# A change to a kernel

A Trainium2 kernel in raw Bass. Each change is traced through the code before it is run; then its result is given, and at the end why.

## The inputs

From the reference program:

~~~python
kernel_name = 'mk_audio_tower_d1_tok_audfeat512_r4_6028d5'
~~~

The reference program's inputs, by name, type and shape:

~~~text
x: float32 [8, 375, 128]
L0_tok_W: float32 [128, 640]
L0_tok_b: float32 [128]
L0_tok_gamma: float32 [128]
L0_tok_beta: float32 [128]
L0_attn_in_proj_w: float32 [512, 128]
L0_attn_x_proj_w: float32 [33, 256]
L0_attn_dt_w: float32 [256, 1]
L0_attn_dt_b: float32 [256]
L0_attn_conv_w: float32 [256, 1, 3]
L0_attn_conv_b: float32 [256]
L0_attn_A_log: float32 [256, 16]
L0_attn_D_param: float32 [256]
L0_attn_out_w: float32 [128, 256]
L0_attn_ln_g: float32 [256]
L0_attn_ln_b: float32 [256]
L0_ffn_w1: float32 [64, 128, 256]
L0_ffn_b1: float32 [64, 256]
L0_ffn_w2: float32 [64, 256, 128]
L0_ffn_b2: float32 [64, 128]
L0_ffn_router_w: float32 [128, 64]
L0_ffn_router_b: float32 [64]
~~~

## The kernel

This version passes the check below. Parts that the changes do not touch are left out, as marked.

~~~python
import math
from contextlib import ExitStack
import numpy as np
import concourse.bass as bass
from concourse import mybir
F32 = mybir.dt.float32
F16 = mybir.dt.float16
BF16 = mybir.dt.bfloat16
ALU = mybir.AluOpType
ACT = mybir.ActivationFunctionType
AX = mybir.AxisListType
P = 128
SEQS, FRAMES, DIM = 8, 375, 128
TAPS = 5
T = FRAMES - TAPS + 1
TOKENS = SEQS * T
INNER, HALVES = 256, 2
STATES = 16
EXPERTS, HIDDEN, TOPK = 64, 256, 42
EPS = 1e-5
BIAS = 32
# ... lines 22 to 26 left out
PASSES = 6
WIDE = -(-TOKENS // PASSES)
PAD = PASSES * WIDE - TOKENS
FULL_TILES = WIDE // P
PART = WIDE - FULL_TILES * P
# ... lines 32 to 35 left out
GROUP = 8
GROUPS = EXPERTS // GROUP
# ... lines 38 to 40 left out
EARLY = 2
TOWER_IN = 16 * 13
FIRST_IN = 16 * 5
XSCALE, WSCALE = 16.0, 16.0
CSCALE = 1024.0
# ... lines 46 to 53 left out
def done(turn):
    return turn + 1 + BIAS
def build(nc, x, tok_w, tok_b, gamma, beta, in_w, xproj_w, dt_w, dt_b, conv_w, conv_b, a_log, d_par,
          out_w, ln_g, ln_b, w1, b1, w2, b2, router_w, router_b, out):
    with ExitStack() as kept:
        def keep(name, shape, dt=F32):
            return kept.enter_context(nc.sbuf_tensor(name, shape, dt))
        hT = keep("hT", [P, TOKENS + PAD])
        ident = keep("ident", [P, P])
# ... lines 63 to 65 left out
        comb = keep("comb", [P, TOKENS + PAD], F16)
# ... lines 67 to 138 left out
def clear(nc, sems):
    nums = sorted(s.num for s in sems)
    first = nums[0]
    for at, num in enumerate(nums):
        if at + 1 == len(nums) or nums[at + 1] != num + 1:
            nc.gpsimd.sem_clear(range(first, num + 1))
            first = nums[min(at + 1, len(nums) - 1)]
    nc.all_engine_barrier()
def whole(nc, hT, ident, ones_ln, x_hi, x_lo, comb, consts, early, setup, dt_row, tower_in,
          loaded, first_in, w1, w2, out, begin):
    sems = []
    with ExitStack() as ctx:
# ... lines 151 to 155 left out
        def bank(name, shape=(P, 512)):
# ... lines 157 to 160 left out
        vec, rb, out_gT, out_bias, rw_neg, ones_row, ones_inner, eps, root_at, ln_scale, b2_hi, b2_lo, sel = (
# ... lines 162 to 203 left out
        yb, cen2, sq2 = (sb(n, [P, HALVES, T]) for n in ("yb", "cen2", "sq2"))
        yz, yn = yb, cen2
        rs2, cen3, sq3, rs3, xn3, lnv, step_2, r0_2, r0sq_2 = (
# ... lines 207 to 209 left out
        top, ssum, srec, wsum, wrec = (sb(n, [P, 3]) for n in ("top", "ssum", "srec", "wsum", "wrec"))
# ... lines 211 to 221 left out
        BUFS = 4
        W_GROUP = 4 * GROUP_COLS
        w_all = late("w_all", [P, GROUPS * W_GROUP], F16)
        m = [late(f"m{i}", [P, HALVES, WIDE]) for i in range(BUFS)]
        m_hi = [late(f"m_hi{i}", [P, HALVES, WIDE], F16) for i in range(BUFS)]
        m_lo = [late(f"m_lo{i}", [P, HALVES, WIDE], F16) for i in range(BUFS)]
        o_T = late("o_T", [P, WIDE])
        o_rows = late("o_rows", [P, FULL_TILES + 1, P])
        pair = [bank(f"pair{i}", (P, 2 * 512)) for i in range(2)]
        ysum = [bank(f"ysum{i}") for i in range(HALVES)]
# ... lines 232 to 240 stand in the diff
        z_bank, xp_bank, out_bank = post[:, HALVES * P:2 * HALVES * P], ysum[0], ysum[1]
        first_mean = [conv[0], conv[2]]
        first_x = [[conv[1], conv[3]], [ysum[0], ysum[1]]]
        first_z = [[conv[0], post], [post, pre]]
# ... lines 245 to 247 left out
        def sem(name):
            sems.append(ctx.enter_context(nc.semaphore(name)))
            return sems[-1]
        x_in = [sem(f"x_in{i}") for i in range(4)]
        w_in, vecs_in = sem("w_in"), sem("vecs_in")
        ident_ready, ones_ready = sem("ident_ready"), sem("ones_ready")
        flipped, flip_copied = sem("flipped"), sem("flip_copied")
        conv_ready, conv_out, stats_ready = sem("conv_ready"), sem("conv_out"), sem("stats_ready")
        bn_vector, bn_scalar = sem("bn_vector"), sem("bn_scalar")
        MOMENTS, VEPS, BN_PRODUCT, BN_STEP, BN_RSTD, BN_GAIN = range(1, 7)
        BN_LN, BN_R0, BN_R0SQ = range(1, 4)
        scaled, normed = sem("scaled"), sem("normed")
        xp_zeroed, pick_made, pick_ready = (sem(n) for n in ("xp_zeroed", "pick_made", "pick_ready"))
        tap_rows_ready, rw_ready = sem("tap_rows_ready"), sem("rw_ready")
        eps_ready, waited = sem("eps_ready"), sem("waited")
        zero_ready, a_capped_ready, a_exp_ready, a_neg_ready = (
            sem(n) for n in ("zero_ready", "a_capped_ready", "a_exp_ready", "a_neg_ready"))
        in_flipped, xp_flipped, out_flipped = sem("in_flipped"), sem("xp_flipped"), sem("out_flipped")
        in_copied, xp_copied, out_copied = sem("in_copied"), sem("xp_copied"), sem("out_copied")
        bias_summed, bias_ready = sem("bias_summed"), sem("bias_ready")
        pe_events = {n: sem(n) for n in (
# ... lines 269 to 271 left out
        act_events = {n: sem(n) for n in (
# ... lines 273 to 276 left out
        dve_events = {n: sem(n) for n in (
# ... lines 278 to 286 left out
        ev = {**pe_events, **act_events, **dve_events, **pool_events, **sp_events}
        def tokens(buf, b, at=0, n=T, parts=slice(0, P)):
# ... lines 289 to 297 left out
        def rsqrt_scalar(act, i, b, var):
# ... lines 299 to 302 left out
            if i == 3:
                act.activation(r0[i][:], lnv[:], ACT.Exp, scale=-0.5, bias=ln_scale[:]).then_inc(ev[f"r0_steps{i}"], 1)
            else:
                act.activation(r0[i][:], lnv[:], ACT.Exp, scale=-0.5).then_inc(ev[f"r0_steps{i}"], 1)
# ... lines 307 to 309 left out
        def rsqrt_vector(dve, i, b, var):
            dve.wait_ge(ev[f"r0_squared{i}"], done(b))
            dve.wait_ge(ev[f"rs{i}_ready"], done(b - 1))
            dve.scalar_tensor_tensor(out=step[i][:], in0=var, scalar=EPS, in1=r0sq[i][:],
                                     op0=ALU.add, op1=ALU.mult).then_inc(ev[f"vr_ready{i}"], 1)
        def newton_step(act, i, b):
            act.wait_ge(ev[f"vr_ready{i}"], done(b))
            act.activation(step[i][:], step[i][:], ACT.Identity, scale=-0.5, bias=root_at[:]).then_inc(ev[f"step_ready{i}"], 1)
        def make_root(eng, i, b, free, at):
            eng.wait_ge(ev[f"step_ready{i}"], done(b))
            eng.wait_ge(ev[free], at)
            eng.tensor_tensor(rs[i][:], step[i][:], r0[i][:], ALU.mult).then_inc(ev[f"rs{i}_ready"], 1)
        WHEN = {
# ... lines 323 to 326 left out
            "z_in1": 29, "raw3": 31, "silu": 31, "sum_up": 5, "gate": 4, "mean2": 6, "center2": 8, "sq2": 9,
            "var2": 8, "rsqrt2_scalar": 10, "rsqrt2_vector": 12, "newton2": 12, "root2": 11, "norm2": 12, "out_proj": 14, "residual": 17,
            "mean3": 15, "center3": 19, "sq3": 17, "var3": 19, "rsqrt3_scalar": 20, "rsqrt3_vector": 23, "newton3": 23, "root3": 24,
            "norm3": 24, "logits": 26, "x_high": 28, "x_low": 30, "top": 29, "exp": 26, "probs": 30, "exp_again": 29,
            "drop1": 31, "drop2": 32, "drop3": 33, "weights": 34, "cw_high": 33, "cw_low": 32, "comb_flip": 33, "comb_out": 34,
# ... lines 332 to 345 stand in the diff
            bank = in_bank(b)
            if hit(at, "mean1"):
                pe.wait_ge(normed, b + 1)
                if b == 2:
# ... lines 350 to 352 left out
                pe.matmul(bank[:, 0:T], ones_ln[:], tokens(hT, b), start=True, stop=True).then_inc(ev["mean1"], 1)
            if hit(at, "var1"):
                pe.wait_ge(ev["sq1_ready"], done(b))
                pe.matmul(bank[:, 0:T], ones_ln[:], sq1[:], start=True, stop=True).then_inc(ev["var1"], 1)
# ... lines 357 to 365 left out
            for h in range(HALVES):
                if hit(at, f"z_in{h}"):
                    pe.wait_ge(ev["raw_ready"], done(4 * b + 1 + h))
                    pe.matmul(bank[:, 0:T], z_T[:, h, :], xn1[:, 1:T + 1], start=True, stop=True).then_inc(ev["z_ready"], 1)
# ... lines 370 to 388 left out
        def in_scalar(act, b, at):
            bank = in_bank(b)
# ... lines 391 to 455 left out
        def in_vector(dve, b, at):
            bank = in_bank(b)
# ... lines 458 to 504 left out
            eng.tensor_tensor(yz[:], yb[:], zg[b % 3][:], ALU.mult).then_inc(ev["gated"], 1)
# ... lines 506 to 532 left out
        def sum_states(pe, b, s):
# ... lines 534 to 541 left out
            last.then_inc(ev["summed"], 1)
            if s == NS - 1:
                pe.wait_ge(ev["summed"], done(n))
# ... lines 545 to 556 left out
        def decays(act, b, s):
# ... lines 558 to 561 left out
            for h in range(HALVES):
                last = act.activation(dA[s % DEEP][:, h, 1:T], delta[q][:, h, 1:T], ACT.Exp, scale=a_neg[:, h, s:s + 1])
            last.then_inc(ev["dA_ready"], 1)
        def early_scalar(act, b, at):
            if hit(at, "early_high") and b < EARLY * SPLITS:
                if b == 0:
                    act.wait_ge(out_copied, 2)
                    act.wait_ge(bias_ready, 1)
# ... lines 570 to 577 stand in the diff
                grp, layer, i = b // SPLITS, b % SPLITS // 2, b % 2
                pool.wait_ge(early_scaled, b + 1)
                pool.tensor_tensor(split_part(1, grp, layer, i), staged(layer, i), split_part(0, grp, layer, i), ALU.subtract
                                   ).then_inc(early_lo, 1)
        def scan_scalar(act, b, s, beside):
            if s + AHEAD < NS:
                decays(act, b, s + AHEAD)
            elif b + 1 < SEQS:
# ... lines 586 to 593 left out
        def scan_vector(dve, b, s, beside):
# ... lines 595 to 600 left out
            dve.tensor_tensor(by_half, dx[q][:], by_half, ALU.mult).then_inc(ev["bx_ready"], 1)
# ... lines 602 to 610 left out
        def scan_gpsimd(pool, b, s, beside):
# ... lines 612 to 614 left out
            pool.wait_ge(ev[f"c_in{s % DEEP}"], 16 * (NS // DEEP * b + s // DEEP + 1) + BIAS)
            pool.wait_ge(ev["summed"], done(n - HC_DEEP))
# ... lines 617 to 619 left out
        def post_tensor(pe, b, at, when=WHEN):
            if hit(at, "mean2", when):
                pe.wait_ge(ev["gated"], done(b))
                if b == 0:
                    pe.wait_ge(ev["raw_ready"], done(4 * 2 + 3))
                pe.wait_ge(ev["comb_ready"], done(b - 1))
                for h in range(HALVES):
                    last = pe.matmul(post[:, 0:T], ones_inner[:], yz[:, h, :], start=(h == 0), stop=(h == 1))
                last.then_inc(ev["mean2"], 1)
            if hit(at, "var2", when):
                pe.wait_ge(ev["sq2_ready"], done(b))
                for h in range(HALVES):
                    last = pe.matmul(post[:, 0:T], ones_inner[:], sq2[:, h, :], start=(h == 0), stop=(h == 1))
                last.then_inc(ev["var2"], 1)
            if hit(at, "out_proj", when):
                pe.wait_ge(ev["yn_ready"], done(b))
                for h in range(HALVES):
                    last = pe.matmul(post[:, 0:T], out_gT[:, h, :], yn[:, h, :], start=(h == 0), stop=(h == 1))
                last.then_inc(ev["proj_ready"], 1)
            if hit(at, "mean3", when):
                pe.wait_ge(ev["h_ready"], done(b))
                pe.matmul(post[:, 0:T], ones_ln[:], tokens(hT, b), start=True, stop=True).then_inc(ev["mean3"], 1)
            if hit(at, "var3", when):
                pe.wait_ge(ev["sq3_ready"], done(b))
                pe.matmul(post[:, 0:T], ones_ln[:], sq3[:], start=True, stop=True).then_inc(ev["var3"], 1)
            if hit(at, "logits", when):
                pe.wait_ge(ev["xn3_ready"], done(b))
                for i, at in enumerate(ROUTE_AT):
                    pe.matmul(post[:, i * EXPERTS:(i + 1) * EXPERTS], xn3[:, at:at + P], rw_neg[:], start=True, stop=False)
                    last = pe.matmul(post[:, i * EXPERTS:(i + 1) * EXPERTS], ones_row[:], rb[:], start=False, stop=True)
                last.then_inc(ev["logits_ready"], 1)
            if hit(at, "comb_flip", when):
                pe.wait_ge(ev["cw_ready"], done(b))
                for i, at in enumerate(ROUTE_AT):
                    last = pe.transpose(post[:, at:at + P], cw[:, i, :, :].rearrange("p a e -> p (a e)"), ident[:])
                last.then_inc(ev["comb_flipped"], 1)
        def post_scalar(act, b, at, when=WHEN):
# ... lines 657 to 703 left out
        def post_vector(dve, b, at, when=WHEN):
# ... lines 705 to 752 left out
            if hit(at, "weights", when):
# ... lines 754 to 762 left out
                dve.scalar_tensor_tensor(out=cw[:, :, 0, :], in0=wm[:], scalar=CSCALE, in1=over_experts(wrec[:]),
                                         op0=ALU.mult, op1=ALU.mult).then_inc(ev["cw_big_ready"], 1)
        def post_gpsimd(pool, b, at, when=WHEN):
            if hit(at, "gate", when):
                make_gate(pool, b)
            if hit(at, "root2", when):
                make_root(pool, 2, b, "yn_ready", done(b - 1))
            if hit(at, "norm2", when):
                make_norm2(pool, b)
            if hit(at, "root3", when):
                make_root(pool, 3, b, "xn3_ready", done(b - 1))
            if hit(at, "norm3", when):
                make_norm3(pool, b)
            if hit(at, "x_low", when):
                pool.wait_ge(ev["xhi_ready"], done(b))
                pool.tensor_tensor(tokens(x_lo, b), xn3[:], tokens(x_hi, b), ALU.subtract).then_inc(ev["xlo_ready"], 1)
            if hit(at, "cw_low", when):
                pool.wait_ge(ev["cw_hi_ready"], done(b))
                pool.tensor_tensor(cw[:, :, 1, :], cw[:, :, 0, :], cw_hi[:], ALU.subtract).then_inc(ev["cw_ready"], 1)
        def steps(eng, in_stage, dt_stage, scan_stage, post_stage, b, early_stage=None):
            for s in range(NS):
                def beside(half):
# ... lines 785 to 797 left out
                    if b + 2 < SEQS:
                        in_stage(eng, b + 2, at)
                    if early_stage:
                        early_stage(eng, b, at)
                scan_stage(eng, b, s, beside)
# ... lines 803 to 810 stand in the diff
                eng.sem_inc(ev[name], BIAS + UNUSED.get(name, 0))
        def first_center(dve, b, cen):
            dve.wait_ge(ev["mean1"], done(b))
            dve.tensor_tensor(cen, tokens(hT, b), first_mean[b][:, 0:T], ALU.subtract).then_inc(ev["cen1_ready"], 1)
        def first_rsqrt_scalar(act, b, r0, r0sq):
# ... lines 816 to 818 left out
            act.activation(r0[:], lnv[:], ACT.Exp, scale=-0.5).then_inc(ev["r0_steps1"], 1)
            act.wait_ge(ev["r0_steps1"], done(2 * b + 1))
            act.activation(r0sq[:], r0[:], ACT.Square).then_inc(ev["r0_squared1"], 1)
        def first_norm(dve, b, cen, r0, r0sq, step, rs, xn):
            dve.wait_ge(ev["r0_squared1"], done(b))
            dve.scalar_tensor_tensor(out=step[:], in0=first_mean[b][:, 0:T], scalar=EPS, in1=r0sq[:],
                                     op0=ALU.add, op1=ALU.mult).then_inc(ev["vr_ready1"], 1)
            dve.wait_ge(ev["vr_ready1"], done(b))
            dve.scalar_tensor_tensor(out=rs[:], in0=step[:], scalar=-3.0, in1=r0[:],
                                     op0=ALU.add, op1=ALU.mult).then_inc(ev["rs1_ready"], 1)
            dve.wait_ge(ev["rs1_ready"], done(b))
            dve.scalar_tensor_tensor(out=xn[:, 1:T + 1], in0=cen, scalar=-0.5, in1=rs[:],
                                     op0=ALU.mult, op1=ALU.mult).then_inc(ev["xn1_ready"], 1)
# ... lines 832 to 841 left out
            last.then_inc(ev["xc_ready"], 1)
        def first_silu_z(act, b):
            for h in range(HALVES):
                act.wait_ge(ev["z_ready"], done(2 * b + h))
# ... lines 846 to 852 stand in the diff
        b2_hi_ready, b2_ready = sem("b2_hi_ready"), sem("b2_ready")
        up_ready = [sem(f"up{h}_ready") for h in range(HALVES)]
        cast_ready, gelu_done, m_ready = sem("cast_ready"), sem("gelu_done"), sem("m_ready")
        hi_ready, down_done = sem("hi_ready"), sem("down_done")
        lo_ready = {"dve": sem("dve_lo_ready"), "pool": sem("pool_lo_ready")}
        o_ready, o_flipped, rows_ready, stored = (
# ... lines 859 to 864 stand in the diff
        LAYERS = 2
        SPLITS = 2 * LAYERS
        def weight(part, layer, grp, j, h):
            return w_all[:, bass.ds(W_GROUP * grp + (2 * part + layer) * GROUP_COLS + (HALVES * j + h) * P, P)]
        def span(buf, b):
            return buf[:, bass.ds(b * WIDE, WIDE)]
        def wait_lo(eng, group, j):
            who = LO_ON[j % GROUP]
            per = LO_ON.count(who)
            eng.wait_ge(lo_ready[who], done(per * group + LO_ON[:j].count(who)))
        def wait_split(pe, grp, count):
            if grp < EARLY:
# ... lines 877 to 944 stand in the diff
                act.wait_ge(up_ready[h], done(n))
                act.activation(m[j % BUFS][:, h, :], up_bank[j % 2][h][:, 0:WIDE], ACT.Gelu, scale=1 / (XSCALE * WSCALE),
                               bias=b1_T[:, bass.ds(BLOCKS * grp + HALVES * j + h, 1)]).then_inc(gelu_done, 1)
        def high(act, n, j):
# ... lines 949 to 966 stand in the diff
                high(act, n, GROUP - 1)
        def staged(layer, i):
            return stage[i][:].rearrange("p (c k) -> p k c", k=BLOCKS) if layer == 0 else stage[i][:]
        def split_part(part, grp, layer, i):
            at = W_GROUP * grp + (2 * part + layer) * GROUP_COLS
# ... lines 972 to 1054 stand in the diff
        X_GROUPS, W_GROUPS = -(-ROW_TILES // 4), -(-TAPS // 4)
        LOAD_TILES = [(0, 4), (4, 12), (12, ROW_TILES - 1)]
        block = ctx.enter_context(nc.Block())
        @block.sync
        def _(sp):
            start(sp, sp_events)
            sp.dma_start(wrow[:], tok_w).then_inc(w_in, 16)
            for i, (a, z) in enumerate(LOAD_TILES):
# ... lines 1063 to 1067 left out
            for dst, src, into in later_loads:
                sp.dma_start(dst, src).then_inc(into, 16)
            def load(g, layer, i):
# ... lines 1071 to 1073 left out
                else:
                    sp.wait_ge(split_lo, at - 1 - EARLY * SPLITS)
                sp.dma_start(*weight_load(stage, w1, w2, g, layer, i)).then_inc(stage_in[i], 16)
            for b in range(SEQS):
# ... lines 1078 to 1080 left out
                sp.wait_ge(ev["c_stored"], 16 * (b + 1) + BIAS)
                for s in range(NS):
                    n = NS * b + s
                    sp.wait_ge(ev["hc_ready"], done(n - DEEP))
                    sp.dma_start(cs[s % DEEP][:], c_rows[q][s:s + 1, :].broadcast_to([P, T])).then_inc(ev[f"c_in{s % DEEP}"], 16)
# ... lines 1086 to 1088 left out
            sp.sem_inc(stored, BIAS)
# ... lines 1090 to 1092 left out
            def store(b, last_rows):
                sp.wait_ge(rows_ready, done(b))
                sp.dma_start(out_tokens[bass.ds(b * WIDE, FULL_TILES * P), :].rearrange("(n p) d -> p n d", p=P),
                             o_rows[:, 0:FULL_TILES, :]).then_inc(stored, 16)
# ... lines 1097 to 1103 left out
        def _(pool):
            start(pool, pool_events)
            pool.memset(ident[:], 0.0).then_inc(ident_ready, 1)
# ... lines 1107 to 1134 left out
            for i in range(2):
                pool.wait_ge(sel_made, i + 1)
                pool.affine_select(out=sel_raw[:], in_=sel_raw[:], compare_op=ALU.not_equal, fill=SELSCALE,
                                   base=-(EXPERTS - 1) - EXPERTS * i, pattern=[[1, EXPERTS]], channel_multiplier=1
                                   ).then_inc(sel_made, 1)
            pool.wait_ge(sel_made, 3)
            UNITS = P // GROUP
            for a, z in ((0, GROUP), (GROUP, EXPERTS)):
                pool.tensor_copy(sel[:, a * UNITS:z * UNITS].rearrange("p (e r) -> p e r", r=UNITS),
                                 sel_raw[:, a:z].unsqueeze(2).broadcast_to([P, z - a, UNITS])).then_inc(sel_ready, 1)
            for buf in (x_hi, x_lo, comb, hT):
# ... lines 1146 to 1152 stand in the diff
            start(pe, pe_events)
            for sm in (*up_ready, cast_ready, down_done, o_flipped):
                pe.sem_inc(sm, BIAS)
            pe.wait_ge(ident_ready, 2)
            pe.wait_ge(w_in, 16)
            for g in range(W_GROUPS):
                for k in range(4 * g, min(4 * g + 4, TAPS)):
                    last = pe.transpose(flip[g % 2][:, k % 4, :], wrow[:, k * DIM:(k + 1) * DIM], ident[:])
# ... lines 1161 to 1199 left out
            for b in range(2):
                pe.wait_ge(normed, b + 1)
                pe.matmul(first_mean[b][:, 0:T], ones_ln[:], tokens(hT, b), start=True, stop=True).then_inc(ev["mean1"], 1)
# ... lines 1203 to 1232 left out
                cast_states(pe, 0, st)
            run(pe, in_tensor, dt_tensor, scan_tensor, post_tensor)
            pe.wait_ge(sel_ready, 2)
            pe.wait_ge(b2_ready, 1)
            pe.wait_ge(padded, 4)
# ... lines 1238 to 1251 stand in the diff
        def _(act):
            start(act, act_events)
            for sm in (gelu_done, hi_ready, rows_ready):
                act.sem_inc(sm, BIAS)
            act.preload_act_table_set("natural_log_exp_and_others")
            for g in range(W_GROUPS):
                n = min(4, TAPS - 4 * g)
                act.wait_ge(flipped, g + 1)
                act.copy(wT[:, 4 * g:4 * g + n, :], flip[g % 2][:, 0:n, :]).then_inc(flip_copied, 1)
# ... lines 1261 to 1276 left out
            act.activation(bn_r0[:], bn_log[:], ACT.Exp, scale=-0.5).then_inc(bn_scalar, 1)
# ... lines 1278 to 1288 left out
            act.copy(z_T[:], z_bank.rearrange("p (n e) -> p n e", e=P)).then_inc(in_copied, 1)
# ... lines 1290 to 1297 left out
            act.wait_ge(first_in, FIRST_IN)
            act.copy(b2_hi[:], b2_in[:]).then_inc(b2_hi_ready, 1)
# ... lines 1300 to 1307 left out
            dt_scalar(act, 0, "dt_exp")
            dt_scalar(act, 0, "dt_rec")
            dt_scalar(act, 0, "dt_squares")
            act.wait_ge(a_neg_ready, 1)
# ... lines 1312 to 1327 stand in the diff
            for sm in (m_ready, lo_ready["dve"], o_ready):
                dve.sem_inc(sm, BIAS)
            dve.memset(xp_T[:], 0.0).then_inc(xp_zeroed, 1)
            for b in range(SEQS):
                if b == 5:
                    dve.wait_ge(tower_in, TOWER_IN)
                    for i in range(3):
                        for h in range(HALVES):
                            last = dve.tensor_scalar(tap_rows[:, i, h, :], in_rows[:, h, :], taps[:, h, i:i + 1], None, ALU.mult)
                    last.then_inc(tap_rows_ready, 1)
                    dve.tensor_scalar(a_capped[:], a_raw[:], A_LOG_CAP, None, ALU.min).then_inc(a_capped_ready, 1)
                    dve.tensor_scalar(rw_neg[:], rw[:], -1 / XSCALE, None, ALU.mult).then_inc(rw_ready, 1)
                dve.wait_ge(conv_out, b + 1)
                dve.bn_stats(stats[:, b, :], hT[:, b * T:(b + 1) * T]).then_inc(stats_ready, 1)
            dve.wait_ge(stats_ready, SEQS)
            dve.bn_aggr(mv[:], stats[:].rearrange("p b s -> p (b s)")).then_inc(bn_vector, 1)
            dve.wait_ge(bn_vector, MOMENTS)
            dve.tensor_scalar(veps[:], mv[:, 1:2], EPS, None, ALU.add).then_inc(bn_vector, 1)
            dve.wait_ge(bn_scalar, BN_R0SQ)
            dve.wait_ge(bn_vector, VEPS)
            dve.tensor_tensor(bn_step[:], bn_r0sq[:], veps[:], ALU.mult).then_inc(bn_vector, 1)
            dve.wait_ge(bn_vector, BN_PRODUCT)
            dve.tensor_scalar(bn_step[:], bn_step[:], -0.5, 1.5, ALU.mult, ALU.add).then_inc(bn_vector, 1)
            dve.wait_ge(bn_vector, BN_STEP)
            dve.tensor_tensor(rstd[:], bn_step[:], bn_r0[:], ALU.mult).then_inc(bn_vector, 1)
            dve.wait_ge(bn_vector, BN_RSTD)
            dve.wait_ge(vecs_in, 48)
            dve.tensor_tensor(gain[:], rstd[:], vecs[:, 1:2], ALU.mult).then_inc(bn_vector, 1)
            dve.wait_ge(bn_vector, BN_GAIN)
            def scale_bn(b):
                at = hT[:, b * T:(b + 1) * T]
                dve.tensor_scalar(at, at, mv[:, 0:1], gain[:, 0:1], ALU.subtract, ALU.mult).then_inc(scaled, 1)
# ... lines 1360 to 1382 left out
            dve.tensor_scalar(a_neg[:], a_exp[:], -1.0, None, ALU.mult).then_inc(a_neg_ready, 1)
# ... lines 1384 to 1387 left out
            dve.tensor_tensor(b2_lo[:], b2_in[:], b2_hi[:], ALU.subtract).then_inc(b2_ready, 1)
            dt_vector(dve, 0, "b_c_rest")
            dt_vector(dve, 0, "b_c_low")
            make_dt_s(dve, 0)
            make_series(dve, 0, 0)
# ... lines 1393 to 1407 stand in the diff
        "L0_ffn_router_w", "L0_ffn_router_b"]
_COLUMNS = ["L0_tok_b", "L0_tok_gamma", "L0_tok_beta", "L0_attn_dt_b", "L0_attn_conv_b", "L0_attn_D_param",
            "L0_attn_ln_g", "L0_attn_ln_b"]
def kernel(**inputs):
# ... lines 1412 to 1430 left out
~~~

## The check

Each version is built for the chip and then run in the instruction-level simulator with its race detector on. The run must end, and the outputs must be finite and agree with the reference within bounds. A version can fail by a data race, a semaphore race, a deadlock, NaN or inf, wrong values, a read of memory that it has not written, or a refusal by the build. The simulator fills memory that was never written with NaN and refuses most reads of bytes that still belong to an earlier tile.

## Change 1, to the kernel above

~~~diff
--- before.py
+++ after.py
@@ -232,9 +232,10 @@
         pre = bank("pre")
         post = bank("post")
         up_bank = [[pair[j][:, h * 512:(h + 1) * 512] for h in range(HALVES)] for j in range(2)]
-        cast = [pre, ysum[0]]
+        cast = [post, pre]
         y = ysum[1]
-        turned = post
+        turned = ysum[0]
+        opening_y = [ysum[1], ysum[0]]
         flip = [ysum[i][:].rearrange("p (a b) -> p a b", b=P) for i in range(2)]
         conv = [pair[i // 2][:, i % 2 * 512:(i % 2 + 1) * 512] for i in range(4)]
         tap_banks = [pre[:, 0:HALVES * P], pre[:, HALVES * P:2 * HALVES * P], post[:, 0:HALVES * P]]
@@ -332,14 +333,15 @@
             "early_high": 12, "early_low": 14,
         }
         TAIL = {
-            "sum_up": 0, "gate": 0, "mean2": 0, "center2": 2, "sq2": 3, "var2": 3, "rsqrt2_scalar": 5, "rsqrt2_vector": 5,
-            "newton2": 5, "root2": 5, "norm2": 5, "out_proj": 6, "residual": 7, "mean3": 7, "center3": 9, "sq3": 9,
-            "var3": 8, "rsqrt3_scalar": 10, "rsqrt3_vector": 10, "newton3": 12, "root3": 11, "norm3": 11, "logits": 12, "x_high": 14,
-            "x_low": 15, "top": 13, "exp": 14, "probs": 14, "exp_again": 15, "drop1": 15, "drop2": 16, "drop3": 16,
-            "weights": 16, "cw_high": 17, "cw_low": 15, "comb_flip": 15, "comb_out": 21,
+            "sum_up": 0, "gate": 0, "mean2": 4, "center2": 5, "sq2": 6, "var2": 7, "rsqrt2_scalar": 8, "rsqrt2_vector": 9,
+            "newton2": 10, "root2": 10, "norm2": 10, "out_proj": 12, "residual": 13, "mean3": 14, "center3": 15, "sq3": 16,
+            "var3": 17, "rsqrt3_scalar": 18, "rsqrt3_vector": 19, "newton3": 20, "root3": 20, "norm3": 20, "logits": 22, "x_high": 22,
+            "x_low": 23, "top": 23, "exp": 24, "probs": 24, "exp_again": 25, "drop1": 25, "drop2": 26, "drop3": 26,
+            "weights": 27, "cw_high": 28, "cw_low": 28, "comb_flip": 29, "comb_out": 29,
         }
+        LEFT = {"cw_high": 1, "comb_flip": 2, "comb_out": 3}
         def hit(at, name, when=WHEN):
-            return at == (name if isinstance(at, str) else when[name])
+            return at == (name if isinstance(at, str) else when.get(name))
         def in_bank(b):
             return post if b == 2 else pre
         def in_tensor(pe, b, at):
@@ -570,8 +572,8 @@
                     act.wait_ge(pick_ready, 1)
                     act.wait_ge(sel_ready, 2)
                     act.wait_ge(rw_ready, 1)
-                split_high(act, b // SPLITS, b % SPLITS // 2, b % 2)
-                act.wait_ge(split_hi[0], b + 1)
+                early_high(act, b // SPLITS, b % SPLITS // 2, b % 2)
+                act.wait_ge(early_hi, b + 1)
                 act.activation(stage[b % 2][:], stage[b % 2][:], ACT.Copy, scale=WSCALE).then_inc(early_scaled, 1)
         def early_gpsimd(pool, b, at):
             if hit(at, "early_low") and b < EARLY * SPLITS:
@@ -803,8 +805,12 @@
         def run(eng, in_stage, dt_stage, scan_stage, post_stage, early_stage=None):
             for b in range(SEQS):
                 steps(eng, in_stage, dt_stage, scan_stage, post_stage, b, early_stage)
+        def finish_routing(eng, post_stage):
             for at in range(2 * NS, 3 * NS):
                 post_stage(eng, SEQS - 2, at)
+        def chains(eng, post_stage, item):
+            post_stage(eng, SEQS - 2, item, LEFT)
+            post_stage(eng, SEQS - 1, item, TAIL)
         UNUSED = {"raw_ready": 2 * 2 * HALVES, "step_ready1": 2}
         def start(eng, events):
             for name in events:
@@ -846,7 +852,7 @@
                 last = act.activation(zg[b][:, h, :], first_z[b][h][:, 0:T], ACT.Silu)
             last.then_inc(ev["zg_ready"], 1)
         stage_in = [sem(f"stage{i}_in") for i in range(2)]
-        split_hi, split_lo = [sem(f"split{i}_hi") for i in range(2)], sem("split_lo")
+        early_hi, split_hi, split_lo = sem("early_hi"), sem("split_hi"), sem("split_lo")
         padded = sem("padded")
         early_scaled, early_lo = sem("early_scaled"), sem("early_lo")
         sel_made, sel_ready = sem("sel_made"), sem("sel_ready")
@@ -859,6 +865,8 @@
             sem("o_ready"), sem("o_flipped"), sem("rows_ready"), sem("stored"))
         UP_AHEAD = 3
         POST_GROUP = 5
+        OPENING = [(0, 0), (1, 0), (0, 1), (1, 1), *((grp, p) for grp in range(2, GROUPS) for p in range(2))]
+        ONE_CAST = 4
         LAST = NS * SEQS - 1
         LO_ON = ["dve", "pool", "pool", "pool"] * 2
         STORES = 2
@@ -877,68 +885,95 @@
                 pe.wait_ge(early_lo, SPLITS * grp + count)
             else:
                 pe.wait_ge(split_lo, SPLITS * (grp - EARLY) + count)
-        def spread(pe, b, grp, u):
-            n = EXPERTS * b + GROUP * grp
-            pe.wait_ge(m_ready, done(n - GROUP - 1))
-            pe.matmul(cast[u][:, 0:WIDE], sel[:, bass.ds(P * grp, P)], span(comb, b), start=True, stop=True).then_inc(cast_ready, 1)
-        def up(pe, b, grp, j):
-            n = EXPERTS * b + GROUP * grp + j
+        def cast_bank(k):
+            return pre if k < ONE_CAST else cast[k % 2]
+        def spread(pe, b, grp, k, bank):
+            if isinstance(k, int) and k < ONE_CAST:
+                pe.wait_ge(m_ready, done(GROUP * k - 1))
+            elif isinstance(k, int) and k == ONE_CAST:
+                pe.wait_ge(ev["comb_ready"], done(SEQS - 1))
+            else:
+                pe.wait_ge(m_ready, done(GROUP * k - GROUP - 1))
+            pe.matmul(bank[:, 0:WIDE], sel[:, bass.ds(P * grp, P)], span(comb, b), start=True, stop=True).then_inc(cast_ready, 1)
+        def up(pe, b, grp, j, n):
             for h in range(HALVES):
                 pe.wait_ge(gelu_done, done(2 * (n - 2) + h))
                 w_h, w_l = (weight(part, 0, grp, j, h) for part in range(2))
                 pe.matmul(up_bank[j % 2][h][:, 0:WIDE], w_h, span(x_hi, b), start=True, stop=False)
                 pe.matmul(up_bank[j % 2][h][:, 0:WIDE], w_h, span(x_lo, b), start=False, stop=False)
                 pe.matmul(up_bank[j % 2][h][:, 0:WIDE], w_l, span(x_hi, b), start=False, stop=True).then_inc(up_ready[h], 1)
-        def down(pe, b, grp, j, last):
-            n = EXPERTS * b + GROUP * grp + j
-            pe.wait_ge(hi_ready, done(n))
-            wait_lo(pe, GROUPS * b + grp, j)
+        def down(pe, k, grp, j, last, into):
+            pe.wait_ge(hi_ready, done(GROUP * k + j))
+            wait_lo(pe, k, j)
             for h in range(HALVES):
                 w_h, w_l = (weight(part, 1, grp, j, h) for part in range(2))
-                pe.matmul(y[:, 0:WIDE], w_h, m_hi[j % BUFS][:, h, :], start=False, stop=False)
-                pe.matmul(y[:, 0:WIDE], w_h, m_lo[j % BUFS][:, h, :], start=False, stop=False)
-                mm = pe.matmul(y[:, 0:WIDE], w_l, m_hi[j % BUFS][:, h, :], start=False, stop=last and h == HALVES - 1)
+                pe.matmul(into[:, 0:WIDE], w_h, m_hi[j % BUFS][:, h, :], start=False, stop=False)
+                pe.matmul(into[:, 0:WIDE], w_h, m_lo[j % BUFS][:, h, :], start=False, stop=False)
+                mm = pe.matmul(into[:, 0:WIDE], w_l, m_hi[j % BUFS][:, h, :], start=False, stop=last and h == HALVES - 1)
             mm.then_inc(down_done, 1)
-        def tensor_start(pe, b):
-            pe.wait_ge(o_ready, done(b - 1))
-            pe.matmul(y[:, 0:WIDE], b2_hi[:], span(comb, b), start=True, stop=False)
-            pe.matmul(y[:, 0:WIDE], b2_lo[:], span(comb, b), start=False, stop=False)
-        def turn_back(pe, b):
+        def tensor_start(pe, b, into):
+            pe.matmul(into[:, 0:WIDE], b2_hi[:], span(comb, b), start=True, stop=False)
+            pe.matmul(into[:, 0:WIDE], b2_lo[:], span(comb, b), start=False, stop=False)
+        def turn_back(pe, b, into=turned):
             pe.wait_ge(o_ready, done(b))
             pe.wait_ge(rows_ready, done(b - 1))
             for i, (a, z) in enumerate(OUT_TILES):
-                last = pe.transpose(turned[0:z, i * P:(i + 1) * P], o_T[:, a:a + z], ident[:])
+                last = pe.transpose(into[0:z, i * P:(i + 1) * P], o_T[:, a:a + z], ident[:])
             last.then_inc(o_flipped, 1)
-        def tensor_group(pe, b, grp, u, first, tail, end, between=None):
+        def tensor_opening(pe):
+            for k, (grp, p) in enumerate(OPENING):
+                for j in range(GROUP):
+                    to_k, to_j = (k, j + UP_AHEAD) if j + UP_AHEAD < GROUP else (k + 1, j + UP_AHEAD - GROUP)
+                    to_grp, to_p = OPENING[to_k] if to_k < len(OPENING) else (0, 2)
+                    if to_j == 0:
+                        if to_p == 0:
+                            wait_split(pe, to_grp, 2)
+                        if to_k == 2:
+                            pe.wait_ge(ev["xlo_ready"], done(SEQS - 2))
+                        if to_k == len(OPENING):
+                            pe.wait_ge(ev["xlo_ready"], done(SEQS - 1))
+                        if to_k >= ONE_CAST:
+                            spread(pe, to_p, to_grp, to_k, cast_bank(to_k))
+                    up(pe, to_p, to_grp, to_j, GROUP * to_k + to_j)
+                    if to_j == 1 and 0 < to_k < ONE_CAST:
+                        spread(pe, to_p, to_grp, to_k, cast_bank(to_k))
+                    if j == 0 and grp == 0:
+                        tensor_start(pe, p, opening_y[p])
+                    if p == 0 and j % (GROUP // 2) == 0:
+                        wait_split(pe, grp, 3 + j // (GROUP // 2))
+                    down(pe, k, grp, j, grp == GROUPS - 1 and j == GROUP - 1, opening_y[p])
+                    chains(pe, post_tensor, GROUP * k + j)
+                    if k == len(OPENING) - 1 and j == 2:
+                        turn_back(pe, 0, opening_y[0])
+        def tensor_group(pe, b, grp, u, tail, end, between=None):
+            k = GROUPS * b + grp
             for j in range(GROUP):
                 ahead = j + UP_AHEAD
                 if not (tail and end and ahead >= GROUP):
                     to_b, to_grp, to_j = b, grp, ahead
                     if ahead >= GROUP:
                         to_b, to_grp, to_j = (b + 1, 0, ahead - GROUP) if tail else (b, grp + 1, ahead - GROUP)
-                    if first and not (tail and ahead >= GROUP) and to_j == 0:
-                        wait_split(pe, to_grp, 2)
-                    if first and tail and to_j == 0:
-                        pe.wait_ge(ev["xlo_ready"], done(SEQS - 1))
-                        pe.wait_ge(ev["comb_ready"], done(SEQS - 1))
+                    to_k = GROUPS * to_b + to_grp
                     if to_j == 0:
-                        spread(pe, to_b, to_grp, 1 - u)
-                    up(pe, to_b, to_grp, to_j)
+                        if isinstance(k, int) and k == GROUPS * 2:
+                            pe.wait_ge(o_ready, done(1))
+                        spread(pe, to_b, to_grp, to_k, cast[1 - u])
+                    up(pe, to_b, to_grp, to_j, GROUP * to_k + to_j)
                 if j == 0 and isinstance(grp, int) and grp == 0:
-                    tensor_start(pe, b)
-                if first and j % (GROUP // 2) == 0:
-                    wait_split(pe, grp, 3 + j // (GROUP // 2))
-                down(pe, b, grp, j, tail and j == GROUP - 1)
-                if first:
-                    post_tensor(pe, SEQS - 1, GROUP * grp + j, TAIL)
+                    if isinstance(b, int) and b == 2:
+                        pe.wait_ge(rows_ready, done(0))
+                    else:
+                        pe.wait_ge(o_ready, done(b - 1))
+                    tensor_start(pe, b, y)
+                down(pe, k, grp, j, tail and j == GROUP - 1, y)
                 if between and u == 0 and j == 2:
                     between()
-        def gelu(act, b, grp, j):
-            n = EXPERTS * b + GROUP * grp + j
+        def gelu(act, k, grp, j):
+            n = GROUP * k + j
             if j >= BUFS:
-                wait_lo(act, GROUPS * b + grp, j - BUFS)
+                wait_lo(act, k, j - BUFS)
             else:
-                wait_lo(act, GROUPS * b + grp - 1, j - BUFS + GROUP)
+                wait_lo(act, k - 1, j - BUFS + GROUP)
             if isinstance(n, int) and n == 0:
                 act.wait_ge(ev["scan_done"], done(LAST))
             for h in range(HALVES):
@@ -949,18 +984,30 @@
             act.wait_ge(m_ready, done(n))
             act.wait_ge(down_done, done(n - BUFS))
             act.copy(m_hi[j % BUFS][:], m[j % BUFS][:]).then_inc(hi_ready, 1)
-        def scalar_group(act, b, grp, u, first, tail, end, between=None):
+        def copy_rows(act, b, source=turned):
+            act.wait_ge(o_flipped, done(b))
+            act.wait_ge(stored, 16 * STORES * b + BIAS)
+            act.copy(o_rows[:, 0:FULL_TILES, :], source[:, 0:FULL_TILES * P].rearrange("p (n d) -> p n d", d=P))
+            act.copy(o_rows[0:PART, FULL_TILES, :], source[0:PART, FULL_TILES * P:(FULL_TILES + 1) * P]
+                     ).then_inc(rows_ready, 1)
+        def scalar_opening(act):
+            for k, (grp, p) in enumerate(OPENING):
+                for j in range(GROUP):
+                    n = GROUP * k + j
+                    gelu(act, k, grp, j)
+                    if n > 0:
+                        if n == 1:
+                            act.wait_ge(ev["summed"], done(LAST))
+                        high(act, n - 1, (j - 1) % GROUP)
+                    chains(act, post_scalar, n)
+                    if k == len(OPENING) - 1 and j == 4:
+                        copy_rows(act, 0, opening_y[0])
+        def scalar_group(act, b, grp, u, tail, end, between=None):
+            k = GROUPS * b + grp
             for j in range(GROUP):
-                n = EXPERTS * b + GROUP * grp + j
-                gelu(act, b, grp, j)
-                if first and not tail and j in (2, 4) and grp + 1 >= EARLY:
-                    split_high(act, grp + 1, 0, j // 2 - 1)
-                if not (first and isinstance(grp, int) and grp == 0 and j == 0):
-                    if first and n == 1:
-                        act.wait_ge(ev["summed"], done(LAST))
-                    high(act, n - 1, (j - 1) % GROUP)
-                if first:
-                    post_scalar(act, SEQS - 1, GROUP * grp + j, TAIL)
+                n = GROUP * k + j
+                gelu(act, k, grp, j)
+                high(act, n - 1, (j - 1) % GROUP)
                 if between and u == 1 and j == 1:
                     between()
             if end and tail:
@@ -972,83 +1019,94 @@
             if layer == 0:
                 return w_all[:, at:at + GROUP_COLS].rearrange("p (k c) -> p k c", k=BLOCKS)[:, :, i * P // 2:(i + 1) * P // 2]
             return w_all[:, at + i * STAGE_COLS:at + (i + 1) * STAGE_COLS]
-        def split_high(eng, grp, layer, i):
+        def early_high(act, grp, layer, i):
             if grp == 0 and layer == 0:
-                eng.wait_ge(first_in, FIRST_IN)
+                act.wait_ge(first_in, FIRST_IN)
             else:
-                eng.wait_ge(stage_in[i], 16 * (LAYERS * grp + layer))
-            if grp >= EARLY:
-                eng.wait_ge(ev["summed"], done(LAST))
-                eng.wait_ge(ev["gated"], done(SEQS - 1))
+                act.wait_ge(stage_in[i], 16 * (LAYERS * grp + layer))
+            act.activation(split_part(0, grp, layer, i), staged(layer, i), ACT.Copy, scale=WSCALE).then_inc(early_hi, 1)
+        def parts_of(k):
+            if k < 4:
+                return [(EARLY, k // 2, k % 2)]
+            return [(k // 2 + 1, k % 2, i) for i in range(2)] if k // 2 + 1 < GROUPS else []
+        def split_high(dve, grp, layer, i):
+            dve.wait_ge(stage_in[i], 16 * (LAYERS * grp + layer))
+            dve.wait_ge(ev["summed"], done(LAST))
+            dve.wait_ge(ev["gated"], done(SEQS - 1))
             if grp >= POST_GROUP:
-                eng.wait_ge(ev["comb_ready"], done(SEQS - 1))
-            if grp < EARLY or layer == 0:
-                eng.activation(split_part(0, grp, layer, i), staged(layer, i), ACT.Copy, scale=WSCALE
-                               ).then_inc(split_hi[0], 1)
-            else:
-                eng.tensor_scalar(split_part(0, grp, 1, i), staged(1, i), WSCALE, None, ALU.mult
-                                  ).then_inc(split_hi[1], 1)
+                dve.wait_ge(ev["comb_ready"], done(SEQS - 1))
+            dve.tensor_scalar(split_part(0, grp, layer, i), staged(layer, i), WSCALE, None, ALU.mult).then_inc(split_hi, 1)
         def split_low(dve, grp, layer, i):
-            at = 2 * (grp - EARLY) + i + 1
-            dve.wait_ge(split_hi[layer], at + (EARLY * SPLITS if layer == 0 else 0))
+            dve.wait_ge(split_hi, SPLITS * (grp - EARLY) + LAYERS * layer + i + 1)
             dve.scalar_tensor_tensor(out=split_part(1, grp, layer, i), in0=staged(layer, i), scalar=WSCALE,
                                      in1=split_part(0, grp, layer, i), op0=ALU.mult, op1=ALU.subtract
                                      ).then_inc(split_lo, 1)
-        def weigh(dve, b, grp, u, j):
-            n = EXPERTS * b + GROUP * grp + j
+        def weigh(dve, k, j, bank):
+            n = GROUP * k + j
             dve.wait_ge(gelu_done, done(2 * n + 1))
             if isinstance(n, int) and n < BUFS:
                 dve.wait_ge(ev["summed"], done(LAST))
             if j == 0:
-                dve.wait_ge(cast_ready, done(GROUPS * b + grp))
+                dve.wait_ge(cast_ready, done(k))
             dve.tensor_tensor(m[j % BUFS][:], m[j % BUFS][:],
-                              cast[u][:, 0:WIDE].unsqueeze(1).broadcast_to([P, HALVES, WIDE]), ALU.mult).then_inc(m_ready, 1)
+                              bank[:, 0:WIDE].unsqueeze(1).broadcast_to([P, HALVES, WIDE]), ALU.mult).then_inc(m_ready, 1)
         def low(eng, n, j):
             eng.wait_ge(hi_ready, done(n))
             eng.wait_ge(down_done, done(n - BUFS))
             eng.tensor_tensor(m_lo[j % BUFS][:], m[j % BUFS][:], m_hi[j % BUFS][:], ALU.subtract).then_inc(lo_ready[LO_ON[j]], 1)
-        def vector_group(dve, b, grp, u, first, tail, end, between=None):
+        def add_up(dve, b, item, source=y):
+            dve.wait_ge(down_done, done(item))
+            dve.wait_ge(o_flipped, done(b - 1))
+            dve.scalar_tensor_tensor(out=o_T[:], in0=source[:, 0:WIDE], scalar=1 / CSCALE, in1=span(hT, b),
+                                     op0=ALU.mult, op1=ALU.add).then_inc(o_ready, 1)
+        def vector_opening(dve):
+            for k, (grp, p) in enumerate(OPENING):
+                parts = parts_of(k)
+                for j in range(GROUP):
+                    n = GROUP * k + j
+                    weigh(dve, k, j, cast_bank(k))
+                    if n > 0 and LO_ON[(j - 1) % GROUP] == "dve":
+                        low(dve, n - 1, (j - 1) % GROUP)
+                    for part, at in zip(parts, (2, 5)):
+                        if j == at:
+                            split_high(dve, *part)
+                        if j == at + 1:
+                            split_low(dve, *part)
+                    chains(dve, post_vector, n)
+                    if k == len(OPENING) - 1 and j == 1:
+                        add_up(dve, 0, GROUP * k - 1, opening_y[0])
+        def vector_group(dve, b, grp, u, tail, end, between=None):
+            k = GROUPS * b + grp
             for j in range(GROUP):
-                n = EXPERTS * b + GROUP * grp + j
-                weigh(dve, b, grp, u, j)
-                if LO_ON[(j - 1) % GROUP] == "dve" and not (first and isinstance(grp, int) and grp == 0 and j == 0):
+                n = GROUP * k + j
+                weigh(dve, k, j, cast[u])
+                if LO_ON[(j - 1) % GROUP] == "dve":
                     low(dve, n - 1, (j - 1) % GROUP)
-                if first and grp >= EARLY and j == 0:
-                    split_low(dve, grp, 1, 1)
-                if first and not tail and grp + 1 >= EARLY:
-                    if j in (2, 4):
-                        split_low(dve, grp + 1, 0, j // 2 - 1)
-                    if j in (5, 7):
-                        split_high(dve, grp + 1, 1, j // 2 - 2)
-                    if j == 6:
-                        split_low(dve, grp + 1, 1, 0)
-                if first:
-                    post_vector(dve, SEQS - 1, GROUP * grp + j, TAIL)
                 if between and u == 0 and j == 1:
                     between()
             if end and tail and LO_ON[GROUP - 1] == "dve":
                 low(dve, n, GROUP - 1)
-        def gpsimd_group(pool, b, grp, u, first, tail, end, between=None):
+        def gpsimd_opening(pool):
+            for k in range(len(OPENING)):
+                for j in range(GROUP):
+                    if LO_ON[j] == "pool":
+                        low(pool, GROUP * k + j, j)
+                    chains(pool, post_gpsimd, GROUP * k + j)
+        def gpsimd_group(pool, b, grp, u, tail, end, between=None):
             for j in range(GROUP):
                 if LO_ON[j] == "pool":
                     low(pool, EXPERTS * b + GROUP * grp + j, j)
-                if first:
-                    post_gpsimd(pool, SEQS - 1, GROUP * grp + j, TAIL)
-        def sequence(eng, group, b, first=False, end=False, between=None):
-            if first:
-                for grp in range(GROUPS):
-                    group(eng, b, grp, grp % 2, first, grp == GROUPS - 1, end, between)
-                return
+        def sequence(eng, group, b, end=False, between=None):
             for u in range(2):
-                group(eng, b, u, u, first, False, end, between)
+                group(eng, b, u, u, False, end, between)
             with eng.Fori(1, GROUPS // 2 - 1) as two_groups:
                 for u in range(2):
-                    group(eng, b, 2 * two_groups + u, u, first, False, end)
+                    group(eng, b, 2 * two_groups + u, u, False, end)
             for u in range(2):
-                group(eng, b, GROUPS - 2 + u, u, first, u == 1, end)
+                group(eng, b, GROUPS - 2 + u, u, u == 1, end)
         def passes(eng, group, between=None):
-            sequence(eng, group, 0, first=True)
-            with eng.Fori(1, PASSES - 1) as b:
+            sequence(eng, group, 2, between=between and (lambda: between(1)))
+            with eng.Fori(3, PASSES - 1) as b:
                 sequence(eng, group, b, between=between and (lambda: between(b - 1)))
             sequence(eng, group, PASSES - 1, end=True, between=between and (lambda: between(PASSES - 2)))
         x_rows = x.rearrange("b t d -> (b t) d")
@@ -1146,7 +1204,9 @@
                 pool.memset(buf[:, TOKENS:TOKENS + PAD], 0.0).then_inc(padded, 1)
             pool.sem_inc(lo_ready["pool"], BIAS)
             run(pool, in_gpsimd, dt_gpsimd, scan_gpsimd, post_gpsimd, early_gpsimd)
+            finish_routing(pool, post_gpsimd)
             pool.wait_ge(ev["summed"], done(LAST))
+            gpsimd_opening(pool)
             passes(pool, gpsimd_group)
         @block.tensor
         def _(pe):
@@ -1238,14 +1298,15 @@
             pe.wait_ge(ev["xlo_ready"], done((WIDE - 1) // T))
             pe.wait_ge(ev["comb_ready"], done((WIDE - 1) // T))
             pe.wait_ge(ev["dtabs_ready"], done(2 * SEQS - 1))
-            spread(pe, 0, 0, 0)
+            spread(pe, 0, 0, 0, cast_bank(0))
             wait_split(pe, 0, 2)
             for j in range(2):
                 pe.wait_ge(ev["scan_done"], done(LAST - 1 + j))
-                up(pe, 0, 0, j)
+                up(pe, 0, 0, j, j)
                 sum_states(pe, SEQS - 1, NS - LAG + j)
-            up(pe, 0, 0, 2)
+            up(pe, 0, 0, 2, 2)
             pe.wait_ge(ev["y_ready2"], done(SEQS - 1))
+            tensor_opening(pe)
             passes(pe, tensor_group, lambda b: turn_back(pe, b))
             turn_back(pe, PASSES - 1)
         @block.scalar
@@ -1312,16 +1373,11 @@
             act.wait_ge(zero_ready, 4 + DEEP)
             for st in range(AHEAD):
                 decays(act, 0, st)
-            def copy_rows(b):
-                act.wait_ge(o_flipped, done(b))
-                act.wait_ge(stored, 16 * STORES * b + BIAS)
-                act.copy(o_rows[:, 0:FULL_TILES, :], turned[:, 0:FULL_TILES * P].rearrange("p (n d) -> p n d", d=P))
-                act.copy(o_rows[0:PART, FULL_TILES, :], turned[0:PART, FULL_TILES * P:(FULL_TILES + 1) * P]
-                         ).then_inc(rows_ready, 1)
             run(act, in_scalar, dt_scalar, scan_scalar, post_scalar, early_scalar)
             act.preload_act_table_set("gelu_and_others")
-            passes(act, scalar_group, copy_rows)
-            copy_rows(PASSES - 1)
+            scalar_opening(act)
+            passes(act, scalar_group, lambda b: copy_rows(act, b))
+            copy_rows(act, PASSES - 1)
         @block.vector
         def _(dve):
             start(dve, dve_events)
@@ -1393,15 +1449,12 @@
             make_series(dve, 0, 1)
             make_delta(dve, 0)
             make_dx(dve, 0)
-            def add_up(b):
-                dve.wait_ge(down_done, done(EXPERTS * b + EXPERTS - 1))
-                dve.wait_ge(o_flipped, done(b - 1))
-                dve.scalar_tensor_tensor(out=o_T[:], in0=y[:, 0:WIDE], scalar=1 / CSCALE, in1=span(hT, b),
-                                         op0=ALU.mult, op1=ALU.add).then_inc(o_ready, 1)
             run(dve, in_vector, dt_vector, scan_vector, post_vector)
+            finish_routing(dve, post_vector)
             dve.wait_ge(padded, 4)
-            passes(dve, vector_group, add_up)
-            add_up(PASSES - 1)
+            vector_opening(dve)
+            passes(dve, vector_group, lambda b: add_up(dve, b, EXPERTS * b + EXPERTS - 1))
+            add_up(dve, PASSES - 1, EXPERTS * PASSES - 1)
 _INS = ["x", "L0_tok_W", "L0_tok_b", "L0_tok_gamma", "L0_tok_beta", "L0_attn_in_proj_w", "L0_attn_x_proj_w",
         "L0_attn_dt_w", "L0_attn_dt_b", "L0_attn_conv_w", "L0_attn_conv_b", "L0_attn_A_log", "L0_attn_D_param",
         "L0_attn_out_w", "L0_attn_ln_g", "L0_attn_ln_b", "L0_ffn_w1", "L0_ffn_b1", "L0_ffn_w2", "L0_ffn_b2",
~~~

### Trace

1. Hunks in order.
- Banks: `cast = [post, pre]`, `turned = ysum[0]`, new `opening_y = [ysum[1], ysum[0]]`.
- `TAIL`: retimed from items 0..21 to 0..29, with new `LEFT`. `hit` uses `when.get`.
- `early_scalar`: calls `early_high`, with new semaphore `early_hi`.
- `run`: loses the `2 * NS..3 * NS` loop. `finish_routing` and `chains` are added.
- Semaphores: `split_hi` becomes one semaphore. `OPENING` and `ONE_CAST = 4` are added.
- Tensor: `spread`, `up`, `down`, `tensor_start` and `turn_back` take explicit banks and indices. New `tensor_opening`.
- Scalar: `copy_rows` moves, new `scalar_opening`. `split_high` moves to Vector.
- Vector and Pool: `vector_opening` and `gpsimd_opening`. `passes` now starts at 2.
- Engine blocks: calls to the new functions. Pool and Vector call `finish_routing`; Tensor and Scalar do not.

2. Sizes. T = 371, TOKENS = 2968, WIDE = ceil(2968/6) = 495 and PAD = 2. OPENING is k0 (0,0), k1 (1,0), k2 (0,1), k3 (1,1), k4 (2,0), k5 (2,1), up to k15 (7,1), so 16 groups and 128 items. Later passes start at b = 2 with k = 16 and n = 128, so the numbering joins up with `n = GROUP * k + j`.

3. Is the batch 6 routing left incomplete by removing the loop? WHEN entries of 32 or more are drop2, drop3, weights, cw_high, cw_low, comb_flip and comb_out. In the printed code weights is on Vector, cw_low on Pool and comb_flip on Tensor. Vector and Pool keep theirs through `finish_routing`, and LEFT gives cw_high 1, comb_flip 2 and comb_out 3. `post_scalar` is left out, so the placement of cw_high and comb_out on Scalar is not visible. Nothing printed contradicts it.

4. Can Pool block in `finish_routing`? `cw_low` waits `cw_hi_ready` done(6), made at Scalar item 1. Scalar needs ups 0 and 1, which Tensor issues before its opening, and `high(0)`, which needs `weigh(0)`. Vector reaches `weigh(0)` after its own routing work and `padded`. Pool has done its earlier scan work by then. No cycle shows. Pool then reaches `low` for item 1, which Tensor's `down` of item 1 needs.

5. Does comb_flip(6) deadlock? Tensor item 2 does down(2), which needs `hi_ready` 2 from Scalar item 3, before the chain there. Then comb_flip waits `cw_ready` 6, and Scalar item 3 follows with comb_out. mean2(7) at Tensor item 4 waits `ev["comb_ready"], done(b - 1)` = done(6). That chain is satisfiable, and it also protects `post`.

6. Early splits. Scalar increments `early_hi` eight times, waiting b + 1 each time, so 1..8 match. Late parts by `parts_of`: k0 (2,0,0), k1 (2,0,1), k2 (2,1,0), k3 (2,1,1), k4 both of (3,0), k5 both of (3,1), up to k13 (7,1). `split_hi` target 4*(grp-2)+2*layer+i+1 runs 1, 2, 3, 4, 5 in that order. Tensor wants `split_lo` 2 at k3 j = 5 and has it from k1. It wants 3 and 4 in k4 and has them from k3. For grp 3, six are needed at k5 j = 5 and are given in k4. The aliasing of `w_all` with the released buffers is left out; `gated` done(7) and `summed` are still waited for.

7. Spreads on `pre`, k < 4. spread(1) is issued when to_j == 1, at k0 j = 6, waiting `m_ready` done(7). weigh(7) needs gelu(7), whose up was issued at j = 4, and lo(3). Vector gets there through chain items up to 6, whose Tensor dependence is mean2 at item 4. spread(1) completes. It overwrites `pre` only after all eight multiplications that read spread(0), so one bank suffices.

8. Spread for k = 4. The branch is `elif isinstance(k, int) and k == ONE_CAST: pe.wait_ge(ev["comb_ready"], done(SEQS - 1))`. Which Tensor item issues it? With UP_AHEAD = 3, `(k + 1, j + UP_AHEAD - GROUP)` gives to_k = 4, to_j = 0 for k = 3, j = 5. That is item 8*3 + 5 = 29. The call `if to_k >= ONE_CAST: spread(...)` comes at the head of that item, before `up`, `down` and `chains`.

9. What feeds `comb_ready` done(7), value 7 + 1 + 32 = 40? Scalar's comb_out of batch 7 reads the result of comb_flip of batch 7. TAIL gives `"comb_flip": 29`, a Tensor action (`pe.transpose(post[:, at:at + P], cw...)` then `comb_flipped`). It runs only in `chains(pe, post_tensor, GROUP * k + j)` at item 29, which stands after the spread and after `down` in the same iteration. Tensor's instruction stream is stopped at the wait, so the transposes behind it are never issued.

10. Could another increment raise the count to 40? Each user treats the semaphore as one per batch on top of BIAS: mean2 uses done(b - 1), the start of the opening uses done((WIDE - 1) // T) = done(1), and UNUSED has no entry for it. The exact incrementing line is in the omitted `post_scalar`. An increment before the flip would also leave `post` and `comb` unguarded, and comb_out depends on the transposes by content. Nor can the LEFT table supply it: that is batch 6 and yields 39.

11. Does anything let the flip go earlier? `post_tensor` for SEQS - 1 is called only with TAIL inside the opening, and the string path of `hit` is not used here. PE reordering does not help: by the Trainium skill's tensor-engine page only LDWEIGHTS are pulled ahead while matmuls stay in program order, and the semaphore wait blocks the sequence. The cycle is therefore Tensor spread(4) → `comb_ready` 7 → Scalar comb_out → `comb_flipped` 7 → Tensor comb_flip, which is behind spread(4).

12. Is a failure met before item 29? `tensor_start` for p = 1 writes `ysum[0]` at k2, after the scan sums are finished and `y_ready2` waited. x for p = 1 spans tokens 495..989, batches 1 and 2, covered by comb_ready(6). The `xlo_ready` done(6) wait at k1 j = 5 is met by Pool's WHEN work. The spread to `post` itself is the one blocked, so no PSUM overlap comes first. Items 4..28 of the chain ascend by stage across engines, for instance weights 27, cw_high 28, cw_low 28.

13. Weighing: the banks, split counts and batch 6 hand-over hold in the printed lines. The one certain fault is the order in Tensor item 29, on every schedule: the wait for batch 7's routing precedes the transposes that routing needs. The forecast is a hang, with Scalar waiting in comb_out, Vector and Pool soon starved, and no output completed.

Verdict before the run: it deadlocks (chance of passing: 4 in 100).

### Result

The version deadlocked.

~~~text
DeadlockException: Deadlock detected!
simulate(): machine quiescent with 22 timeline(s) still parked — deadlock:
  core 0 I-12995: parked on SemWait { wait: SyncWait { sync_type: semaphore, id: 153, ant_name: Some("comb_flipped"), wait_mode: sem_ge_imm, wait_value: Some(40), wait_reg: None }, receive_overhead_ns: 8 }
  core 0 I-1386: parked on SemWait { wait: SyncWait { sync_type: semaphore, id: 243, ant_name: Some("hi_ready"), wait_mode: sem_ge_imm, wait_value: Some(62), wait_reg: None }, receive_overhead_ns: 8 }
  core 0 I-17727: parked on SemWait { wait: SyncWait { sync_type: semaphore, id: 241, ant_name: Some("gelu_done"), wait_mode: sem_ge_imm, wait_value: Some(94), wait_reg: None }, receive_overhead_ns: 7 }
  core 0 I-389: parked on SemWait { wait: SyncWait { sync_type: semaphore, id: 230, ant_name: Some("split_lo"), wait_mode: sem_ge_imm, wait_value: Some(5), wait_reg: None }, receive_overhead_ns: 0 }
  core 0 I-4028: parked on SemWait { wait: SyncWait { sync_type: semaphore, id: 173, ant_name: Some("comb_ready"), wait_mode: sem_ge_imm, wait_value: Some(40), wait_reg: None }, receive_overhead_ns: 29 }
[cut]
~~~

## Trying a fix

Steps 8 and 9 found it: `comb_ready` 40 is Tensor's spread, `comb_flipped` 40 Scalar's item 29. With `hi_ready` 62, `down(29)` also precedes the flip, so the flip must move to item 28. Separately, `add_up` of pass 1 reads `y`, although `opening_y[1]` holds its sum.

~~~diff
--- before.py
+++ after.py
@@ -338,5 +338,5 @@
             "var3": 17, "rsqrt3_scalar": 18, "rsqrt3_vector": 19, "newton3": 20, "root3": 20, "norm3": 20, "logits": 22, "x_high": 22,
             "x_low": 23, "top": 23, "exp": 24, "probs": 24, "exp_again": 25, "drop1": 25, "drop2": 26, "drop3": 26,
-            "weights": 27, "cw_high": 28, "cw_low": 28, "comb_flip": 29, "comb_out": 29,
+            "weights": 27, "cw_high": 28, "cw_low": 28, "comb_flip": 28, "comb_out": 29,
         }
         LEFT = {"cw_high": 1, "comb_flip": 2, "comb_out": 3}
@@ -1454,5 +1454,6 @@
             dve.wait_ge(padded, 4)
             vector_opening(dve)
-            passes(dve, vector_group, lambda b: add_up(dve, b, EXPERTS * b + EXPERTS - 1))
+            passes(dve, vector_group, lambda b: add_up(dve, b, EXPERTS * b + EXPERTS - 1,
+                                                       opening_y[1] if isinstance(b, int) and b == 1 else y))
             add_up(dve, PASSES - 1, EXPERTS * PASSES - 1)
 _INS = ["x", "L0_tok_W", "L0_tok_b", "L0_tok_gamma", "L0_tok_beta", "L0_attn_in_proj_w", "L0_attn_x_proj_w",
~~~

At item 28 `down` needs only Scalar's `high(28)`, which precedes comb_out in item 29, and Pool's `cw_low` needs nothing later. The flip thus precedes spread 4, whose wait stays. Pass 1 then reads `ysum[0]` after item 127 and before `turn_back(1)` overwrites it. The remaining risk lies behind item 29, which the failing run never reached: reuse of left-out buffers, and the hand-over to the loops. The printed counts join there. Chance of passing: 80 in 100.

The patched version passed the check.

The run confirms both edits together, not each alone; the patched version was not run on a chip. It cures both faults and gives up one item of slack before the flip.

"`down` needs only Scalar's `high(28)`" is false: `wait_lo` also needs Vector's `low(28)`, in item 29 before its chains. The `hi_ready` 62 wait is Pool's `low(29)`, since Tensor is parked at the spread, before `down(29)`. "must move to item 28" is too strong: `ONE_CAST = 6` with comb_out at 30 would also order them.

## Why change 1 failed

The rule comes from the code: a queue cannot pass a wait whose increment depends on its own later instruction. The earlier kernel also waited for `comb_ready` before a spread, but at item 61, with comb_flip at 15 and comb_out at 21.

A later wait alone would not do. `down` stands before `chains`, and its `high` comes one Scalar item later, so a flip and its copy-out may not share an item.

The second fault's rule: a sum is read from the bank in which it was accumulated.

A chip would hang as well, since the semaphore waits are in the program.

The trace in hindsight. The forecast was right, by the right cause. Steps 8 and 9 decided it. The result settles step 10's doubt, since `comb_ready` never reached 40.

Step 13 is false in "the banks, split counts and batch 6 hand-over hold in the printed lines", since pass 1 is summed in one bank and read from another. The trace missed this second fault, which the deadlock hid; its effect alone was not run, and the patched version names `opening_y[1]` there.

Step 13 also calls the order of wait and transposes "The one certain fault". Step 5 had placed the `high` that `down` needs one Scalar item later, but the trace did not apply this to batch 7, where flip and copy-out share an item.

Steps 3, 6 and 10 rested partly on left-out lines.

To carry over. When work is interleaved into another loop by an item table, compute for each new wait the item that issues it, lookahead included, and check that whatever this same queue issues to feed it, directly or through other queues, stands earlier on that queue. Check the table's entries against the loop's own waits as well. When accumulators get new banks, check every reader's default argument too.
